# A change to a kernel

A Trainium2 kernel in raw Bass. Each change is traced through the code before it is run; then its result is given, and at the end why.

## The inputs

From the reference program:

~~~python
kernel_name = 'mk_xattn_seq_d4_seqx_r4_0c6d8c'
~~~

The reference program's inputs, by name, type and shape:

~~~text
x: float32 [2, 1024, 256]
ctx_1024: float32 [2, 77, 256]
mask_1xS2_bf0: bool [1, 77]
L0_xattn_norm1_scale: float32 [256]
L0_xattn_norm2_scale: float32 [256]
L0_xattn_Wq: float32 [256, 256]
L0_xattn_bq: float32 [256]
L0_xattn_Wk: float32 [256, 256]
L0_xattn_bk: float32 [256]
L0_xattn_Wv: float32 [256, 256]
L0_xattn_bv: float32 [256]
L0_xattn_Wz: float32 [256, 256]
L0_xattn_bz: float32 [256]
L0_xattn_Wgz: float32 [256, 256]
L0_xattn_bgz: float32 [256]
L0_xattn_Wgh: float32 [256, 256]
L0_xattn_bgh: float32 [256]
L0_xattn_Wg1: float32 [256, 64]
L0_xattn_bg1: float32 [64]
L0_xattn_Wg2: float32 [64, 256]
L0_xattn_bg2: float32 [256]
L0_xattn_Wgc1: float32 [256, 64]
L0_xattn_bgc1: float32 [64]
L0_xattn_Wgc2: float32 [64, 256]
L0_xattn_bgc2: float32 [256]
L0_xattn_Awq: float32 [256, 256]
L0_xattn_abq: float32 [256]
L0_xattn_Awk: float32 [256, 256]
L0_xattn_abk: float32 [256]
L0_xattn_Awv: float32 [256, 256]
L0_xattn_abv: float32 [256]
L0_xattn_Awo: float32 [256, 256]
L0_xattn_abo: float32 [256]
L0_xattn_Wf1: float32 [256, 1024]
L0_xattn_bf1: float32 [1024]
L0_xattn_Wf2: float32 [1024, 256]
L0_xattn_bf2: float32 [256]
L1_xattn_norm1_w: float32 [256]
L1_xattn_norm1_b: float32 [256]
L1_xattn_norm2_w: float32 [256]
L1_xattn_norm2_b: float32 [256]
L1_xattn_norm3_w: float32 [256]
L1_xattn_norm3_b: float32 [256]
L1_xattn_gamma1: float32 [256]
L1_xattn_gamma2: float32 [256]
L1_xattn_fc1_w: float32 [4, 256]
L1_xattn_fc1_b: float32 [4]
L1_xattn_fc2_w: float32 [256, 4]
L1_xattn_fc2_b: float32 [256]
L2_xattn_Wq: float32 [256, 256]
L2_xattn_bq: float32 [256]
L2_xattn_Wk: float32 [256, 256]
L2_xattn_bk: float32 [256]
L2_xattn_Wv: float32 [256, 256]
L2_xattn_bv: float32 [256]
L2_xattn_Wo: float32 [256, 256]
L2_xattn_ln_gamma: float32 [256]
L2_xattn_ln_beta: float32 [256]
L3_xattn_m_norm_w: float32 [256]
L3_xattn_in_proj_w: float32 [256, 1288]
L3_xattn_conv_w: float32 [768, 4]
L3_xattn_conv_b: float32 [768]
L3_xattn_dt_bias: float32 [8]
L3_xattn_A_log: float32 [8]
L3_xattn_D_skip: float32 [8]
L3_xattn_gnorm_w: float32 [512]
L3_xattn_out_proj_w: float32 [512, 256]
L3_xattn_ca_ln_w: float32 [256]
L3_xattn_ca_ln_b: float32 [256]
L3_xattn_Wq: float32 [256, 256]
L3_xattn_Wk: float32 [256, 256]
L3_xattn_Wv: float32 [256, 256]
L3_xattn_Wo: float32 [256, 256]
~~~

## The kernel

This version passes the check below. Parts that the changes do not touch are left out, as marked.

~~~python
# ... lines 1 to 3 stand in the diff
from concourse import mybir
F32 = mybir.dt.float32
BF16 = mybir.dt.bfloat16
I32 = mybir.dt.int32
U8 = mybir.dt.uint8
ALU = mybir.AluOpType
ACT = mybir.ActivationFunctionType
AX = mybir.AxisListType
P = 128
B, S, D, M = 2, 1024, 256, 77
DC = D // P
T = 512
J = S // T
SUB = T // P
# ... lines 18 to 27 left out
    vec, at = {}, 0
# ... lines 29 to 51 left out
CONST = {"ident": (0, 128), "mean": (128, 256), "last": (256, 384),
         "future": (396, 524), "ones": (524, 652), "steep": (390, 391), "eps6": (652, 653), "eps5": (653, 654), "neg": (660, 661), "sel": (661, 665), "half": (665, 667), "head": (667, 675), "row": (675, 678), "same": (678, 806), "copy": (806, 934), "pick": (934, 938), "unit": (938, 942), "later": (942, 943), "first": (943, 944)}
NCONST = 944
NPARTS = 6
def constants():
# ... lines 57 to 60 left out
    put("ident", np.eye(P))
# ... lines 62 to 75 left out
    put("half", (p[:, None] // 16 % 2 == np.arange(2)) * 16 ** -0.5)
# ... lines 77 to 84 left out
    put("first", r < 12)
# ... lines 86 to 93 left out
def xattn_stack_kernel(nc, xT, ctxT, mask, maskc, vecs, m0, m1, m2, rows6, consts, outT):
    vcol, nvec, mats, sizes = layout()
    with ExitStack() as ctx:
# ... lines 97 to 99 left out
        SHARED = (
            (("count", 1), ("q3b_mm", 1), ("sel_mm", J)),
# ... lines 102 to 109 left out
            (("g", 8 * (SWEEPS_BF + SWEEPS_F + 1)), ("dme0", 8)),
            (("z", 4 * J), ("dme1", 8)),
            (("zg", 4 * J), ("ldt", 1), ("dtx0", 8)),
            (("okc", 4), ("dtx1", 8)),
            (("dd", 4), ("dm0", 8)),
# ... lines 115 to 132 stand in the diff
            (("b1_pn", B * J), ("x41", J)),
            (("d_ln", 2 * B), ("ef0", 2 * J)),
            (("d_r", 2 * B), ("ef1", 2 * J)),
            (("b1_ex", B * J), ("xs0", J)),
            (("b1_pt", B * J), ("xs1", J)),
# ... lines 138 to 141 left out
        before, home = {}, {}
# ... lines 143 to 148 left out
        for names in STARTED.values():
# ... lines 150 to 154 left out
        def sem(name):
            name = home.get(name, name)
            if name not in sems:
                sems[name] = ctx.enter_context(nc.semaphore(name))
            return sems[name]
        def after(name, n):
            return sem(name), n + before.get(name, 0)
        X = sb("X", [P, DC, B, S])
# ... lines 163 to 173 left out
        IR = sb("IR", [P, B * J, SUB])
# ... lines 175 to 177 left out
        ps = ctx.enter_context(nc.psum_tensor("ps", [P, 8, 512], F32))
        def cn(name, rows=P):
            return CN[0:rows, CONST[name][0]:CONST[name][1]]
# ... lines 181 to 249 left out
        MXP = [VB[:, b * 1024:b * 1024 + T].rearrange("p (s n) -> p s n", s=SUB) for b in range(B)]
# ... lines 251 to 256 left out
        KEPT = sb("KEPT", [P, DC * B * M + 2 * D + 2 * P + B * 32])
        NXS = KEPT[:, 0:DC * B * M].rearrange("p (c n) -> p c n", c=DC)
        ECA, ECB = (KEPT[:, DC * B * M + k * D:DC * B * M + (k + 1) * D] for k in range(2))
# ... lines 260 to 277 left out
        UTK = c4r.take(SUB, P)
        USR = c4r.take(B, S)
        YSR = c4r.take(B, S)
        MN = c4r.take(B, SUB * J)
        assert c4r.at <= lower
        PE1 = [PX[n][:, 0:8 * T] for n in range(2)]
# ... lines 284 to 296 stand in the diff
        PT1 = [a[0:M, 0, :] for a in XC1]
        c7 = Carver(0)
        XBW = XBC * (T + TAPS - 1)
        xb = [c7.take(XBW) for _ in range(B)]
# ... lines 301 to 326 left out
        XT, WX, SE, YT = ([xb[b][:, k:k + 512] for b in range(B)] for k in (1024, 1536, 2048, 2560))
        LAM, ETR, DTR, LR = (ef[0][:, k * T:(k + 1) * T] for k in range(4))
        WR, RR = (ef[1][:, k * T:(k + 1) * T] for k in range(2))
        WM, EEN = (VB[:, k * T:(k + 1) * T].rearrange("p (s n) -> p s n", s=SUB) for k in range(2))
# ... lines 331 to 346 left out
        class Chain:
# ... lines 348 to 357 left out
            def turn(self):
# ... lines 359 to 363 left out
        def mm(out, lhsT, rhs, first=True, last=True):
            return nc.tensor.matmul(out, lhsT, rhs, start=first, stop=last)
# ... lines 366 to 373 left out
        def bc(a, n, axis):
            a = a.unsqueeze(axis)
            shape = list(a.shape)
            shape[axis] = n
            return a.broadcast_to(shape)
# ... lines 379 to 384 left out
        def rows(q):
            return slice(32 * q, 32 * q + 32)
# ... lines 387 to 425 left out
        def norm_dve(dve, p, j, src, rt, out, mean, xc=None, sq=None, units=BS, at=bank, between=None, then=None):
            if mean:
                for b in units:
                    nc.vector.tensor_tensor(sq[b][:, 0, :], src(b)[:, 0], src(b)[:, 1], ALU.add).then_inc(sem("norm_sum"), 1)
                for b in units:
                    dve.wait_ge(*after("norm_mean", CENTRED[p] + n2(j, b)))
                    nc.vector.tensor_tensor(xc[b], src(b), bc(at(b, 0), DC, 1), ALU.subtract).then_inc(sem("norm_xc"), 1)
# ... lines 433 to 437 left out
            for b in units:
                dve.wait_ge(*after("norm_rt", NORMS[p] + n2(j, b)))
                nc.vector.tensor_tensor(out(b), xc[b] if mean else src(b), bc(rt[b], DC, 1), ALU.mult).then_inc(sem("norm_xn"), 1)
# ... lines 441 to 453 left out
        def prep_act(act, p):
            act.wait_ge(*after("kv_vp", LAYER[p] + 1))
            if PARTS[p] == 1:
                nc.scalar.activation(VS[:, 0, :, :].rearrange("m b n -> m (b n)"), ps[0:M, V_BANK[p], :], ACT.Copy).then_inc(sem("kv_vs"), 1)
                return
            act.wait_ge(*after("vz", 1))
            for k in range(2):
                half = slice(16 * k, 16 * k + 16)
# ... lines 462 to 464 left out
        def prep_dve(dve, p, bias):
            for g in range(2):
                keys = ps[:, K_BANK[p] + g, 0:B * M]
                dve.wait_ge(*after("kv_kp", 2 * LAYER[p] + g + 1))
                if p == "a3":
                    nc.vector.scalar_tensor_tensor(out=KF[:, 0, g, :, :], in0=keys.rearrange("p (b m) -> p b m", b=B), scalar=32 ** -0.5,
                                                   in1=bc(KEEP[:, :], B, 1), op0=ALU.mult, op1=ALU.mult).then_inc(sem("kv_kb"), 1)
                for k in range(PARTS[p]) if p != "a3" else ():
                    nc.vector.tensor_scalar(KF[:, k, g, :, :].rearrange("p b m -> p (b m)"), keys, v(bias, g),
                                            32 ** -0.5 if PARTS[p] == 1 else cn("half")[:, k:k + 1], ALU.add, ALU.mult).then_inc(sem("kv_kb"), 1)
# ... lines 475 to 511 left out
                    last = nc.tensor.transpose(bank(b, 0)[:, s * P:(s + 1) * P], MXP[b][:, s, :], cn("ident"))
# ... lines 513 to 563 left out
        def maxima_dve(dve, p, j, second=None):
            for i, (g, k) in enumerate(key_sets(p)):
                for b in BS:
# ... lines 567 to 570 left out
                    nc.vector.tensor_reduce(where[:, :, :, i] if PARTS[p] == 1 else where[:, :, 2 * k:2 * k + 2, 2 * g:2 * g + 2],
                                            ps[:, 4 * b:4 * b + 4, 0:HALF].rearrange("p r (s m) -> p r s m", m=M), AX.X, ALU.max, negate=True).then_inc(sem("att_mx"), 1)
# ... lines 573 to 597 left out
        def mamba_order():
            for j in range(J):
# ... lines 600 to 623 left out
                for s in range(SUB):
# ... lines 625 to 634 left out
        def xs(b, j):
            return X[:, :, b, tj(j)]
        @block.sync
        def _(sp):
# ... lines 639 to 654 left out
            with sp.Fori(0, J) as j:
                for b in BS:
                    sp.wait_ge(*after("y", n2(j, b)))
                    sp.dma_start(outT[:, :, b, tj(j)], X[:, :, b, tj(j)]).then_inc(sem("st"), 16)
            sp.wait_ge(*after("st", 16 * B * J))
        @block.gpsimd
        def _(pool):
            nc.gpsimd.dma_start(X[:, :, :, :].rearrange("p c b s -> p (c b s)"), xT).then_inc(sem("ld_x"), 16)
# ... lines 663 to 671 left out
            def shares(q):
                pool.wait_ge(*after("b1_ri", q + 1))
                pr = PR[q % B][q // B][:, 0:4, 0:M]
                nc.gpsimd.tensor_tensor(pr, pr, bc(RS[:, q % B, q // B, 0:4], M, 2), ALU.mult).then_inc(sem("b1_pn"), 1)
# ... lines 676 to 678 left out
            nc.gpsimd.memset(MX4.rearrange("p t n -> p (t n)"), 0.0).then_inc(sem("mz"), 1)
# ... lines 680 to 682 left out
            for k in range(2):
                nc.gpsimd.memset(ONE2[:, k, 16 * k:16 * k + 16], 1.0).then_inc(sem("oz"), 1)
            for q in UNITS[B:]:
                shares(q)
            for mo in range(DC):
# ... lines 688 to 694 stand in the diff
                nc.gpsimd.memset(STATE[b], 0.0).then_inc(sem("m0"), 1)
            h3 = lambda a: a.rearrange("p (h n) -> p h n", h=HM)
            for piece, b, j, s in mamba_order():
                if piece == "s1":
                    q = B * j + b
                    pool.wait_ge(*after(of("dtx", b), 4 * j + s + 1))
                    nc.gpsimd.tensor_tensor(h3(WX[b]), h3(XT[b]), bc(WM[:, s, 32 * q:32 * q + HM], PD, 2), ALU.mult).then_inc(sem(of("wx", b)), 1)
            for b in BS:
                pool.wait_ge(*after(of("y7", b), SUB * J))
            nc.gpsimd.memset(VB[:, 0:B * 1024], 0.0).then_inc(sem("mz"), 1)
        @block.tensor
        def _(pe):
            pe.wait_ge(*after("ld_cn", 16))
            def spare(to, n):
                mm(ps[:, to, 0:n], cn("ident"), CN[:, 0:n])
            for n in range(3):
                spare(0, T)
# ... lines 712 to 722 left out
            for c in range(DC):
                last = nc.tensor.transpose(ps[:, 6, c * P:(c + 1) * P], F6C[:, c * P:(c + 1) * P], cn("ident"))
            last.then_inc(sem("s_mm"), 1)
            pe.wait_ge(*after("e6", 1))
            for c in range(DC):
                last = nc.tensor.transpose(ps[:, 7, c * P:(c + 1) * P], E6[:, c * P:(c + 1) * P], cn("ident"))
# ... lines 729 to 733 left out
            for n in range(2):
                spare(3, T)
            wk_, wz = w("WkT", 2), w("WzT", 2)
            for j in range(J):
                for b in BS:
# ... lines 739 to 753 left out
                    for t, to in ((FT6, 6), (ET6, 7)):
                        for c in range(DC):
                            last = mm(ps[:, to, 0:P], t[:, c, :], t[:, c, :], c == 0, c == DC - 1)
# ... lines 757 to 783 left out
                for b in BS:
                    pe.wait_ge(*after("gg", n2(j, b)))
                    for k, (lo, mo, to) in enumerate(((0, 0, 3), (0, 1, 1), (64, 0, 0), (64, 1, 2))):
                        if k == 2:
                            pe.wait_ge(*after("zg", nk(j, 4, 2 * b + 1)))
                        mm(bank(b, to), WA[lo:lo + 64, mats["Wg2c"][1] + mo * P:mats["Wg2c"][1] + (mo + 1) * P], GG[b][lo:lo + 64, :]).then_inc(sem("gam_mm"), 1)
# ... lines 790 to 832 left out
            def counted():
                pe.wait_ge(*after("okc", 2 * B))
                mm(ps[0:1, 1, T - 8:T - 4], cn("ones")[:, 0:1], OKC[:, :]).then_inc(sem("count"), 1)
# ... lines 836 to 892 left out
            def scores1(q, at):
                b, span = part_of(q)
# ... lines 895 to 905 left out
                    last = nc.tensor.transpose(at[0:M, s * P:(s + 1) * P], PR[q % B][q // B][:, s, 0:M], cn("ident"))
                last.then_inc(sem("b1_tr"), 1)
            def mlp(j):
                items = MLP[j]
                for i in range(len(items) + 1):
                    for b in BS:
                        at = bank(b, i % 2)
                        if i >= 2 and i < len(items):
                            read = items[i - 2]
# ... lines 915 to 922 left out
                            else:
                                pe.wait_ge(*after("ff", nk(j, 16, 2 * read + b)))
# ... lines 925 to 964 left out
            for n in range(2):
                spare(0, T)
# ... lines 967 to 972 left out
            spare(3, T)
            spare(3, 256)
# ... lines 975 to 980 left out
            spare(3, 256)
# ... lines 982 to 984 left out
            spare(1, T)
            spare(1, T)
            spare(1, 192)
            for q in UNITS[B:]:
                turned1(q, bank1(q, 1))
            for q in UNITS:
                pe.wait_ge(*after("b1_pt", q + 1))
                last = mm(ps[rows(q), 0, :], NF[0:M, q % B, :], PT1[q])
# ... lines 993 to 1001 left out
            spare(2, 256)
            pe.wait_ge(*after("u5", 1))
            mm(ps[:, 3, :], G6, U5).then_inc(sem("wu_mm"), 1)
            spare(2, 448)
            pe.wait_ge(*after("wu", 1))
            mm(ps[:, 4, :], cn("same"), WU).then_inc(sem("var_mm"), 1)
            def linear(mo, to):
                for q in UNITS:
                    last = mm(ps[:, to + q, :], ECA[rows(q), mo * P:(mo + 1) * P], U5[rows(q)])
                last.then_inc(sem("e_mm"), 1)
            spare(2, 384)
            pe.wait_ge(*after("v_ln", 1))
            linear(0, 4)
            spare(2, 256)
            pe.wait_ge(*after("q3c", 1))
            pe.wait_ge(*after("u6", 1))
            for s in range(SUB):
                last = nc.tensor.transpose(ps[:, 1, s * P:(s + 1) * P], U6[:, s * P:(s + 1) * P], cn("ident"))
            last.then_inc(sem("ut_mm"), 1)
            spare(2, 448)
            pe.wait_ge(*after("ut", 1))
            for q in UNITS:
                mm(ps[:, q, :], cn("copy")[rows(q)], U6[rows(q)]).then_inc(sem("rep_mm"), 1)
            pe.wait_ge(*after("xev", 1))
# ... lines 1026 to 1062 stand in the diff
                    k = 4 * i + g
                    last = mm(ps[rows(g), KEEPS[n], :], UTK[:, g, 32 * (B * i + b):32 * (B * i + b) + 32], PE1[n % 2][:, k * T:(k + 1) * T], i == 0, i == 1)
                last.then_inc(sem("o6_mm"), 1)
            def den(n):
                pe.wait_ge(*after("o6c", n + 1))
                mm(ps[:, KEEPS[n], :], cn("row")[:, 1:2].broadcast_to([P, P]), O6[n]).then_inc(sem("den_mm"), 1)
            def output(n):
                pe.wait_ge(*after("oo", n + 1))
# ... lines 1071 to 1132 stand in the diff
            queries2(0, [0])
            den(3)
            pe.wait_ge(*after("x2", 6))
            queries2(0, [1])
            output(3)
            pe.wait_ge(*after("x2", 4 * B))
# ... lines 1139 to 1145 left out
            def first_squares(g):
                for b in BS:
# ... lines 1148 to 1150 left out
                    else:
                        pe.wait_ge(*after("ra_sqs", b + 1))
                        mm(bank(0, 2 + b), cn("mean"), SQA[b][:, 0, :]).then_inc(sem("ra_ms"), 1)
# ... lines 1154 to 1173 left out
            for piece, b, j, s in mamba_order():
# ... lines 1175 to 1177 left out
                if piece == "in":
# ... lines 1179 to 1181 left out
                    elif k == 0 and b == 0:
                        pe.wait_ge(*after("ra_xn", 1))
                    elif k == 0:
                        pe.wait_ge(*after("ra_xn", 2))
# ... lines 1186 to 1228 left out
                elif piece == "rows":
# ... lines 1230 to 1232 left out
                    pe.wait_ge(sem("rows"), 1)
                    pe.wait_ge(*after(of("iev", 1), 6))
                    for k in range(SUB):
                        last = nc.tensor.transpose(ps[:, 6, k * P:(k + 1) * P], LR[:, k * P:(k + 1) * P], cn("ident"))
# ... lines 1237 to 1239 left out
                        last = nc.tensor.transpose(ps[:, 5, k * P:(k + 1) * P], WR[:, k * P:(k + 1) * P], cn("ident"))
                    last.then_inc(sem("rows_mm"), 1)
                    pe.wait_ge(sem("ltm"), 1)
                    mm(ps[:, 7, :], cn("last"), RN[0]).then_inc(sem("een_mm"), 1)
                elif piece == "sel":
                    pe.wait_ge(sem("lparts"), 1)
                    pe.wait_ge(sem("ld_sel"), 16)
                    if j:
                        pe.wait_ge(*after(of("y7", 0), SUB * j))
# ... lines 1249 to 1295 left out
                        last = nc.tensor.transpose(bank(b, 0)[:, c * P:(c + 1) * P], CV[b][:, c, sub], cn("ident"))
                    last.then_inc(sem(of("xt_mm", b)), 1)
                    nc.tensor.transpose(bank(b, 1)[:, 0:P], CV[b][:, 4, sub], cn("ident"))
# ... lines 1299 to 1324 left out
                elif piece == "out":
                    pe.wait_ge(*after(of("y7", b), SUB * j + SUB))
# ... lines 1327 to 1373 left out
        def _(act):
            act.wait_ge(*after("ld_cn", 16))
            act.wait_ge(*after("ld_vec", 16))
            def squares1(q):
                b, span = part_of(q)
                nc.scalar.activation(SQR1[q], X[:, :, b, span], ACT.Square).then_inc(sem("norm_sq"), 1)
# ... lines 1380 to 1394 left out
            for t, k in ((FT6, 6), (ET6, 7)):
                act.wait_ge(*after("s_mm", k - 5))
                nc.scalar.activation(t, ps[:, k, 0:DC * P].rearrange("p (c n) -> p c n", c=DC), ACT.Copy).then_inc(sem("ft6"), 1)
# ... lines 1398 to 1400 left out
            nc.scalar.activation(GS, ps[:, 7, 0:P], ACT.Copy, scale=D ** -0.5).then_inc(sem("g6"), 1)
# ... lines 1402 to 1405 left out
            for j in range(J):
# ... lines 1407 to 1414 left out
                for b in BS:
                    act.wait_ge(*after("z", nk(j, 4, 2 * b + 1)))
                    nc.scalar.activation(Z16[:, :, b, tj(j)], Z[:, :, b, tj(j)], ACT.Copy).then_inc(sem("z16"), 1)
# ... lines 1418 to 1427 left out
                for b in BS:
                    for k, (dst, bias, to) in enumerate(((GB[b][:, 0], v("bg2", 0), 3), (GB[b][:, 1], v("bg2", 1), 1),
                                                         (SQ[b][:, 0], v("bgc2", 0), 0), (SQ[b][:, 1], v("bgc2", 1), 2))):
                        act.wait_ge(*after("gam_mm", nk(j, 8, 4 * b + k)))
                        nc.scalar.activation(dst, bank(b, to), ACT.Sigmoid, bias=bias).then_inc(sem("gam"), 1)
# ... lines 1433 to 1439 left out
            def gates(j, to=UG, between=None):
                for q in range(2 * B):
# ... lines 1442 to 1444 left out
                    for mo in range(DC):
                        act.wait_ge(*after("hm", nk(j, 8, 2 * q + mo)))
                        act.wait_ge(*after("h", nk(j, 8, 4 + 2 * q + mo)))
                        nc.scalar.activation(to[b][mo], bank(b, 2 * jj + mo), ACT.Sigmoid).then_inc(sem("g"), 1)
# ... lines 1449 to 1475 left out
            for n, (b, mo) in enumerate(AHEAD):
                act.wait_ge(*after("vx_mm", n + 1))
                act.wait_ge(*after("h", 8 * (SWEEPS_BF + SWEEPS_F + 1) + 6 + 2 * b))
                nc.scalar.activation(VX[b][:, mo, :], bank(b, mo), ACT.Copy).then_inc(sem("vx"), 1)
# ... lines 1480 to 1502 left out
            def weighted(q):
                b, span = part_of(q)
                act.wait_ge(*after("norm_xn", NORMS["l1"] + q + 1))
                for c in range(DC):
                    nc.scalar.activation(X[:, c, b, span], XC1[q][:, c, :], ACT.Identity, bias=v("l1b2", c), scale=v("l1w2", c)).then_inc(sem("f"), 1)
# ... lines 1508 to 1511 left out
            def turned1(q, at):
                act.wait_ge(*after("b1_tr", q + 1))
                nc.scalar.activation(PT1[q], at[0:M, :], ACT.Copy).then_inc(sem("b1_pt"), 1)
            def mlp(j):
                for i, item in enumerate(MLP[j]):
                    if item in ("square", "scores"):
                        nc.scalar.preload_act_table_set("natural_log_exp_and_others")
                    for b in BS:
# ... lines 1520 to 1526 left out
                        elif item == "turned":
# ... lines 1528 to 1546 left out
            for q in UNITS[B:]:
                b, span = part_of(q)
                act.wait_ge(*after("norm_xn", NORMS["l1"] + q + 1))
                nc.scalar.activation(X[:, 0, b, span], XC1[q][:, 0, :], ACT.Identity, bias=v("l1b2", 0), scale=v("l1w2", 0)).then_inc(sem("f"), 1)
# ... lines 1551 to 1555 left out
            act.wait_ge(*after("h4_mm", 1))
            nc.scalar.activation(U5, ps[:, 0, :], ACT.Gelu, bias=v("fc1b")).then_inc(sem("h4"), 1)
            nc.scalar.preload_act_table_set("natural_log_exp_and_others")
            nc.scalar.activation(cb("A"), v("alog"), ACT.Exp).then_inc(sem("expa"), 1)
            act.wait_ge(*after("var_mm", 1))
# ... lines 1561 to 1570 stand in the diff
                b, span = part_of(q)
                act.wait_ge(*after("rep_mm", q + 1))
                nc.scalar.activation(USR[:, b, span], ps[:, q, :], ACT.Copy).then_inc(sem("us"), 1)
            for q in UNITS[B:]:
# ... lines 1575 to 1584 stand in the diff
                nc.scalar.activation(RD[n], ps[:, KEEPS[n], :], ACT.Ln).then_inc(sem("d_ln"), 1)
                act.wait_ge(*after("d_ln", n + 1))
                nc.scalar.activation(RD[n], RD[n], ACT.Exp, scale=-1.0).then_inc(sem("d_r"), 1)
            for n in range(2 * B):
                if n == 1:
# ... lines 1590 to 1598 stand in the diff
                for b in BS:
                    for mo in range(DC):
                        act.wait_ge(*after("q2_mm", nk(j, 4, 2 * b + mo)))
                        if j == 0 and b and mo:
                            act.wait_ge(*after("x2_mm", 4 * B))
                        nc.scalar.activation(QS[b][:, mo, :], bank(b, 2 * j + mo), ACT.Identity, bias=v("bq2", mo)).then_inc(sem("att_q"), 1)
            def first_roots(g, b):
                for u in BS:
# ... lines 1607 to 1612 left out
                    elif b == 0:
                        act.wait_ge(*after("ra_ms", u + 1))
# ... lines 1615 to 1625 left out
            for piece, b, j, s in mamba_order():
                n = 4 * j + s
                if piece == "in":
# ... lines 1629 to 1640 left out
                    nc.scalar.activation(XB[b][:, k, TAPS - 1:], inbank(b, j, k), ACT.Copy)
# ... lines 1642 to 1652 left out
                elif piece == "sq":
                    act.wait_ge(*after("x3", 4 * J))
                    for u in BS:
                        nc.scalar.activation(SQ7[u], X[:, :, u, T:2 * T], ACT.Square).then_inc(sem("norm_sq"), 1)
# ... lines 1657 to 1667 left out
                elif piece == "rows":
                    prep_act(act, "a3")
                    act.wait_ge(sem("rows_mm"), 1)
                    nc.scalar.activation(RN[0], ps[:, 6, :], ACT.Copy).then_inc(sem("ltm"), 1)
# ... lines 1672 to 1675 left out
                elif piece == "sel":
# ... lines 1677 to 1679 left out
                    nc.scalar.activation(AE[j], ps[:, 3, :], ACT.Identity, bias=cn("first"), scale=cn("later")).then_inc(sem("ab"), 1)
# ... lines 1681 to 1700 left out
                elif piece == "s1":
# ... lines 1702 to 1711 left out
                    nc.scalar.activation(XT[b], bank(b, 0), ACT.Copy).then_inc(sem(of("dtx", b)), 1)
                    act.wait_ge(*after(of("g7_mm", b), n + 1))
                    nc.scalar.activation(BT[b], bank(b, 1)[:, 0:P], ACT.Copy).then_inc(sem(of("bt", b)), 1)
# ... lines 1715 to 1719 left out
                elif piece == "out":
                    act.wait_ge(*after(of("y7", b), SUB * j + SUB))
# ... lines 1722 to 1748 left out
        def _(dve):
# ... lines 1750 to 1757 left out
            TT(CXC, CX[:, :, :], bc(ps[:, 4, 0:B * M], DC, 1), ALU.subtract).then_inc(sem("cn_xc"), 1)
# ... lines 1759 to 1761 left out
            def normed1(q):
                b, span = part_of(q)
                dve.wait_ge(*after("norm_rt", NORMS["r1"] + q + 1))
                TT(XN[:, :, b, span], X[:, :, b, span], bc(RTR1[q], DC, 1), ALU.mult).then_inc(sem("norm_xn"), 1)
# ... lines 1766 to 1845 left out
            def sweep(j, dst, gate=lambda q: UGB[q % B], opg=OPG, z=Z, aa=AAB, gz=GZB, between=None, last=False):
                for q in range(2 * B + 1):
                    if q == 2 and between:
                        between()
                    if q >= 1:
                        jj, b = (q - 1) // B, (q - 1) % B
                        span = slice(1, T + 1)
# ... lines 1853 to 1855 left out
                        half = slice(jj * T, (jj + 1) * T)
# ... lines 1857 to 1859 left out
                        for mo in range(DC):
                            first = dst[:, mo, b, 0, T * jj:T * jj + 1]
                            nc.vector.tensor_tensor_scan(dst[:, mo, b, jj, span], aa[b][:, mo, :], gz[b][:, mo, :],
                                                         first, ALU.mult, ALU.add).then_inc(sem("h"), 1)
# ... lines 1864 to 1877 left out
            def counted():
                dve.wait_ge(*after("count", 1))
# ... lines 1880 to 1905 left out
            def added0(j):
                for b in BS:
                    for mo in range(DC):
                        xd = X[:, mo, b, tj(j)]
# ... lines 1910 to 1916 left out
            def normed0(j):
                if j == 0:
                    dve.wait_ge(*after("wf1", 2))
                for b in BS:
                    dve.wait_ge(*after("norm_rt", NORMS["r2"] + n2(j, b)))
                    TT(XCM[j][b], xs(b, j), bc(RTB[b], DC, 1), ALU.mult).then_inc(sem("norm_xn"), 1)
            def mlp_added(j):
                for b in BS:
                    dve.wait_ge(*after("f2_mm", n2(j, b)))
                    for mo in range(DC):
                        xd = X[:, mo, b, tj(j)]
                        ins = STT(out=xd, in0=bank(b, 2 + mo), scalar=v("bf2", mo), in1=xd, op0=ALU.add, op1=ALU.add)
                    ins.then_inc(sem("x1"), 1)
            def weighted1(q):
                b, span = part_of(q)
                dve.wait_ge(*after("norm_xn", NORMS["l1"] + q + 1))
                TS(X[:, 1, b, span], XC1[q][:, 1, :], v("l1w2", 1), v("l1b2", 1), ALU.mult, ALU.add).then_inc(sem("fd"), 1)
            def context1(units, at, between=None, then=None):
                dve.wait_ge(*after("x1", units[-1] + 1))
                norm_dve(dve, "l1", 0, lambda q: X[:, :, part_of(q)[0], part_of(q)[1]], RT1, lambda q: XC1[q], True, XC1, SQ1, units, at("mean"), between, then)
                for q in units:
# ... lines 1938 to 1940 left out
                    ch.link(nc.vector.tensor_reduce(MX[:, b, k, 0:4], sc, AX.X, ALU.max, negate=True))
                    TT(PR[b][k][:, 0:4, 0:M], sc, bc(MX[:, b, k, 0:4], M, 2), ALU.add).then_inc(sem("b1_sh"), 1)
                for q in units:
                    dve.wait_ge(*after("b1_ex", q + 1))
                    b, k = q % B, q // B
                    ch.link(nc.vector.tensor_reduce(RS[:, b, k, 0:4], PR[b][k][:, 0:4, 0:M], AX.X, ALU.add))
                    nc.vector.reciprocal(RS[:, b, k, 0:4], RS[:, b, k, 0:4]).then_inc(sem("b1_ri"), 1)
            def ahead_added(*at):
                if at in ((), (0, 1)):
                    for n, (b, mo) in enumerate(AHEAD):
                        dve.wait_ge(*after("vx", n + 1))
                        xd = X[:, mo, b, tj(0)]
                        ins = TT(xd, xd, VX[b][:, mo, :], ALU.add)
# ... lines 1954 to 1965 left out
            TS(NEG3[:, :].rearrange("p (h m) -> p h m", h=4), bc(KEEP[:, :], 4, 1), cn("neg"), None, ALU.mult)
# ... lines 1967 to 1990 left out
            for q in UNITS[B:]:
                b, span = part_of(q)
                dve.wait_ge(*after("rep_mm", q + 1))
                nc.vector.tensor_copy(USR[:, b, span], ps[:, q, :]).then_inc(sem("us"), 1)
            for q in UNITS[:B]:
                b, span = part_of(q)
                dve.wait_ge(*after("rep_mm", B * J + q + 1))
                TS(YSR[:, b, span], ps[:, 4 + q, :], cn("row")[:, 2:3], None, ALU.add).then_inc(sem("ys"), 1)
            for c in range(4):
                TS(w("Wout", 4)[:, c, :], w("Wout", 4)[:, c, :], v("gnw", c), None, ALU.mult)
            def maxima(i, at):
                dve.wait_ge(*after("p1", i + 1))
                nc.vector.tensor_reduce(MN[:, 0, 2 * i:2 * i + 2], ps[:, at:at + 4, :].rearrange("p (t k) n -> p t (k n)", t=2), AX.X, ALU.max,
# ... lines 2004 to 2021 stand in the diff
            def scaled(n):
                dve.wait_ge(*after("d_r", n + 1))
                dve.wait_ge(*after("o6c", n + 1))
                TT(O6[n], O6[n], RD[n], ALU.mult).then_inc(sem("oo"), 1)
            def added(n):
                b, half = n // 2, n % 2
# ... lines 2028 to 2047 stand in the diff
            kept(2)
            added(1)
            scaled(2)
            added(2)
            kept(3)
            scaled(3)
            added(3)
            dve.wait_ge(*after("x2", 4 * B))
            dve.wait_ge(*after("mz", 3))
            def added2(j):
                for b in BS:
                    for mo in range(DC):
                        xd = X[:, mo, b, tj(j)]
                        dve.wait_ge(*after("o2_mm", nk(j, 4, 2 * b + mo)))
                        STT(out=xd, in0=bank(b, mo), scalar=cb("xb2", mo), in1=xd, op0=ALU.add, op1=ALU.add).then_inc(sem("o2"), 1)
                dve.wait_ge(*after("o2", nk(j, 4, 3)))
            def weighted2(j):
                for b in BS:
                    dve.wait_ge(*after("norm_xn", NORMS["x3"] + n2(j, b)))
                    for c in range(DC):
                        TS(X[:, c, b, tj(j)], XC[b][:, c, :], v("lg2", c), v("lb2", c), ALU.mult, ALU.add).then_inc(sem("x3"), 1)
# ... lines 2069 to 2072 left out
            def first_normed():
                for b in BS:
                    dve.wait_ge(*after("norm_rt", NORMS["x3"] + b + 1))
                    TT(XC[b], XC[b], bc(RT2[b], DC, 1), ALU.mult).then_inc(sem("norm_xn"), 1)
                weighted2(0)
                dve.wait_ge(*after("x3", 4))
                for b in BS:
                    ins = TT(SQA[b], X[:, :, b, 0:T], X[:, :, b, 0:T], ALU.mult)
# ... lines 2081 to 2089 left out
            for b in BS:
                TT(SQ2[b][:, 0, :], X[:, 0, b, tj(0)], X[:, 1, b, tj(0)], ALU.add).then_inc(sem("norm_sum"), 1)
            for b in BS:
                dve.wait_ge(*after("norm_mean", CENTRED["x3"] + b + 1))
                TT(XC[b], xs(b, 0), bc(bank(b, 0), DC, 1), ALU.subtract).then_inc(sem("norm_xc"), 1)
            attn_dve(dve, "a2", 1, first_sums, None, first_normed)
            for b in BS:
                dve.wait_ge(*after("ra_rt", b + 1))
                TT(XN3[b], X[:, :, b, 0:T], bc(RTA[b], DC, 1), ALU.mult).then_inc(sem("ra_xn"), 1)
# ... lines 2099 to 2101 left out
            TS(IDB, cn("ident"), 1.0, None, ALU.mult)
# ... lines 2103 to 2106 left out
            def conv(b, j, first):
                dve.wait_ge(*after(of("iev", b), 10 * j + first + 2))
                if first == 4 and j == 0:
# ... lines 2110 to 2118 left out
            def sums3(j):
                for u in BS:
                    TT(SQL[u][:, 0, :], X[:, 0, u, tj(j)], X[:, 1, u, tj(j)], ALU.add).then_inc(sem("norm_sum"), 1)
            def centred3(j):
                for u in BS:
                    dve.wait_ge(*after("norm_mean", CENTRED["l3"] + n2(j, u)))
                    TT(XL[u], xs(u, j), bc(bank(0, 2 + u), DC, 1), ALU.subtract).then_inc(sem("norm_xc"), 1)
# ... lines 2126 to 2132 left out
            def scaled3(j):
                for u in BS:
                    dve.wait_ge(*after("norm_rt", NORMS["l3"] + n2(j, u)))
                    TT(XL[u], XL[u], bc(RTL[u], DC, 1), ALU.mult).then_inc(sem("norm_xn"), 1)
# ... lines 2137 to 2146 left out
            for piece, b, j, s in mamba_order():
# ... lines 2148 to 2168 left out
                elif piece == "xq":
                    for u in BS:
                        dve.wait_ge(*after("norm_rt", NORMS["r3"] + u + 1))
                        TT(XN3[B + u], X[:, :, u, T:2 * T], bc(RT7[u], DC, 1), ALU.mult).then_inc(sem("norm_xn"), 1)
                elif piece == "dt":
# ... lines 2174 to 2184 left out
                    ins.then_inc(sem("rows"), 1)
                    dve.wait_ge(sem("rows"), 1)
# ... lines 2187 to 2190 left out
                    TT(WR.rearrange("p (s n) -> p s n", s=SUB), nls, lr[:, :, P - 1:P].broadcast_to([P, SUB, P]), ALU.add).then_inc(sem("led"), 1)
# ... lines 2192 to 2199 left out
                elif piece == "s2":
                    dve.wait_ge(*after(of("dme", b), n + 1))
                    TT(DM[b], DM[b], bc(bank(b, 1)[:, P:2 * P], HM, 1), ALU.mult).then_inc(sem(of("dm", b)), 1)
# ... lines 2203 to 2220 left out
                elif piece == "out":
# ... lines 2222 to 2228 left out
                    for mo in range(DC):
                        xd, t = X[:, mo, b, j * T:(j + 1) * T], (YT[b], SE[b])[mo]
# ... lines 2231 to 2234 left out
            def output3(j):
                for b in BS:
                    for mo in range(DC):
                        xd = X[:, mo, b, tj(j)]
# ... lines 2239 to 2325 left out
~~~

## The check

Each version is built for the chip and then run in the instruction-level simulator with its race detector on. The run must end, and the outputs must be finite and agree with the reference within bounds. A version can fail by a data race, a semaphore race, a deadlock, NaN or inf, wrong values, a read of memory that it has not written, or a refusal by the build. The simulator fills memory that was never written with NaN and refuses most reads of bytes that still belong to an earlier tile.

## Change 1, to the kernel above

~~~diff
--- before.py
+++ after.py
@@ -1,3 +1,4 @@
+import itertools
 from contextlib import ExitStack
 import numpy as np
 import concourse.bass as bass
@@ -115,18 +116,18 @@
             (("xr", B * J), ("dtr", 1), ("dm1", 8)),
             (("wf1", 2), ("wx0", 8)),
             (("ad", 4), ("iev0", 10 * J)),
-            (("p1", 12), ("g7_mm0", 8)),
+            (("p1", 14), ("g7_mm0", 8)),
             (("rep_mm", 8), ("ra_sqs", B), ("g7_mm1", 8)),
-            (("mn", 12), ("ra_ms", B), ("s70", 8)),
+            (("mn", 14), ("ra_ms", B), ("s70", 8)),
             (("us", 4), ("ra_ln", B), ("s71", 8)),
             (("ys", 4), ("ra_rt", B), ("yr0", 8)),
-            (("p2", 18), ("ra_xn", B), ("yr1", 8)),
-            (("mx4", B), ("y70", 8)),
-            (("mr_mm", B), ("y71", 8)),
+            (("p2", 20), ("ra_xn", B), ("yr1", 8)),
+            (("mx4", 2 * B), ("y70", 8)),
+            (("mr_mm", 2 * B), ("y71", 8)),
             (("o6c", 2 * B), ("cv0", 6 * J)),
             (("oo", 2 * B), ("cv1", 6 * J)),
-            (("um", B), ("wx1", 8)),
-            (("p2e", 18), ("iev1", 10 * J)),
+            (("um", 2 * B), ("wx1", 8)),
+            (("p2e", 20), ("iev1", 10 * J)),
             (("e_mm", 2), ("o6_mm", 4 * B), ("dm_mm0", 8)),
             (("den_mm", 2 * B), ("dm_mm1", 8)),
             (("b1_ri", B * J), ("x40", J)),
@@ -284,13 +285,9 @@
         XE = [PX[1][:, mo * 4 * T:(mo + 1) * 4 * T] for mo in range(DC)]
         O6 = [QS[n // 2][:, n % 2, :] for n in range(2 * B)]
         RD = [XC[n // 2][:, n % 2, :] for n in range(2 * B)]
-        TILES = {0: ((0, 2, 0), (2, 3, 2), (3, 5, 0), (5, 6, 2), (6, 8, 0)),
-                 1: ((0, 2, 0), (2, 3, 2), (3, 5, 0), (5, 6, 2), (6, 8, 0)),
-                 2: ((0, 2, 0), (2, 4, 4), (4, 6, 0), (6, 8, 4)),
-                 3: ((0, 2, 0), (2, 4, 4), (4, 6, 0), (6, 8, 4))}
-        DONE = (0, 5, 10, 14, 18)
+        TILES = ((0, 2, 0), (2, 3, 2), (3, 5, 0), (5, 6, 2), (6, 8, 0))
         KEEPS = (3, 3, 3, 7)
-        OUTS = (2, 6)
+        OUTS = ((4, 6), (4, 6), (4, 6), (2, 6))
         MX4 = VB[:, 0:J * SUB * P].rearrange("p (t n) -> p t n", n=P)
         XC1, SQ1 = XC + QS, ST + [PT[b][:, 0:2] for b in range(B)]
         RT1 = RTB + [PT[b][:, 2] for b in range(B)]
@@ -688,7 +685,7 @@
                 pool.wait_ge(*after("xev", mo + 1))
                 xd = X[:, mo, :, :].rearrange("p b (h t) -> p h b t", h=J)
                 nc.gpsimd.tensor_tensor(xd, xd, XE[mo].rearrange("p (h b t) -> p h b t", h=J, b=B), ALU.add).then_inc(sem("xe"), 1)
-            pool.wait_ge(*after("um", B))
+            pool.wait_ge(*after("um", 2 * B))
             nc.gpsimd.memset(VB[:, 0:B * 1024], 0.0).then_inc(sem("mz"), 1)
             pool.wait_ge(*after("x3", 4 * J))
             for b in BS:
@@ -1026,37 +1023,46 @@
             for q in UNITS:
                 mm(ps[:, 4 + q, :], GS[rows(q)], U6[rows(q)]).then_inc(sem("rep_mm"), 1)
             pe.wait_ge(*after("us", B * J))
-            spare(0, T)
-            spare(0, 256)
-            def maxima(i, to, times=1):
-                for g in tuple(range(4)) * times:
+            linear(1, 0)
+            turn = itertools.count()
+            def strip():
+                return rows(next(turn) % 4)
+            def maxima(i, to):
+                for g in range(4):
                     t, half = 2 * i + g // 2, g % 2
-                    last = mm(ps[:, to + g, :], USR[rows(g), 0, t * P:(t + 1) * P], YSR[rows(g), 0, half * T:(half + 1) * T])
+                    r = strip()
+                    last = mm(ps[:, to + g, :], USR[r, 0, t * P:(t + 1) * P], YSR[r, 0, half * T:(half + 1) * T])
                 last.then_inc(sem("p1"), 1)
-            def maxima1(t):
-                if t >= 2:
-                    pe.wait_ge(*after("mn", t + 3))
-                for half in range(2):
-                    g = 2 * (t % 2) + half
-                    last = mm(ps[:, 4 + g, :], USR[rows(g), 1, t * P:(t + 1) * P], YSR[rows(g), 1, half * T:(half + 1) * T])
+            def maxima1(t, times=1):
+                b, k = t // 8, t % 8
+                if t >= 6:
+                    pe.wait_ge(*after("mn", t - 3))
+                strips = (strip(), strip())
+                for n in range(2 * times):
+                    half, r = n % 2, strips[n % 2]
+                    last = mm(ps[:, 4 + 2 * (t % 2) + half, :], USR[r, b, k * P:(k + 1) * P], YSR[r, b, half * T:(half + 1) * T])
                 last.then_inc(sem("p1"), 1)
-            def turned(b, to):
-                pe.wait_ge(*after("mx4", b + 1))
-                for t in range(SUB * J):
-                    last = nc.tensor.transpose(ps[:, to + t // 4, (t % 4) * P:(t % 4 + 1) * P], MX4[:, t, :], cn("ident"))
+            def turned(n):
+                pe.wait_ge(*after("mx4", n + 1))
+                if n:
+                    pe.wait_ge(*after("p2e", 5 * n - 1))
+                for t in range(SUB):
+                    last = nc.tensor.transpose(ps[:, 2 if n else 0, t * P:(t + 1) * P], MX4[:, 4 * (n % 2) + t, :], cn("ident"))
                 last.then_inc(sem("mr_mm"), 1)
-            def weights(n, m, read):
+            def weights(n, m):
                 b, half = n // 2, n % 2
-                first, past, to = TILES[n][m]
-                if read:
-                    pe.wait_ge(*after("p2e", read))
+                first, past, to = TILES[m]
+                if m < 2:
+                    pe.wait_ge(*after("um", n + 1))
+                if m != 1 and n + m:
+                    pe.wait_ge(*after("p2e", 5 * n + max(0, m - 1)))
                 for k in range(first, past):
-                    g = k % 4
-                    last = mm(ps[:, to + k - first, :], YSR[rows(g), b, k * P:(k + 1) * P], USR[rows(g), b, half * T:(half + 1) * T])
+                    r = strip()
+                    last = mm(ps[:, to + k - first, :], YSR[r, b, k * P:(k + 1) * P], USR[r, b, half * T:(half + 1) * T])
                 last.then_inc(sem("p2"), 1)
             def values(n, i):
                 b = n // 2
-                pe.wait_ge(*after("p2e", DONE[n + 1] if i else DONE[n] + (3 if n < 2 else 2)))
+                pe.wait_ge(*after("p2e", 5 * n + (5 if i else 3)))
                 if i == 0 and n in (1, 2):
                     pe.wait_ge(*after("d_ln", n))
                 for g in range(4):
@@ -1071,62 +1077,62 @@
                 for mo in range(DC):
                     if n:
                         pe.wait_ge(*after("x2", 2 * (n - 1) + mo + 1))
-                    mm(ps[:, OUTS[mo], :], ECB[:, mo * P:(mo + 1) * P], O6[n]).then_inc(sem("x2_mm"), 1)
+                    mm(ps[:, OUTS[n][mo], :], ECB[:, mo * P:(mo + 1) * P], O6[n]).then_inc(sem("x2_mm"), 1)
             def queries2(j, batches):
                 lin_pe(pe, "q2_mm", j, w("Wq2", 2), lambda b, c: X[:, c, b, tj(j)], (2 * j, 2 * j + 1), None, batches)
             pe.wait_ge(*after("ys", B * J))
             maxima(0, 4)
-            maxima(1, 0, 2)
+            pe.wait_ge(*after("xev", 2))
+            maxima(1, 0)
             pe.wait_ge(*after("mn", 1))
-            maxima(2, 4, 2)
-            pe.wait_ge(*after("mn", 2))
-            maxima(3, 0, 2)
-            pe.wait_ge(*after("mn", 3))
-            linear(1, 4)
-            pe.wait_ge(*after("mn", 4))
-            turned(0, 0)
-            pe.wait_ge(*after("xev", 2))
-            maxima1(0)
-            maxima1(1)
-            pe.wait_ge(*after("um", 1))
-            weights(0, 0, 0)
-            weights(0, 1, 0)
-            maxima1(2)
-            weights(0, 2, 1)
-            maxima1(3)
-            weights(0, 3, 2)
-            maxima1(4)
+            maxima1(4, 2)
+            maxima1(5, 2)
+            turned(0)
+            maxima1(6)
+            weights(0, 0)
+            weights(0, 1)
+            maxima1(7)
+            weights(0, 2)
+            maxima1(8)
+            weights(0, 3)
+            maxima1(9)
             values(0, 0)
-            weights(0, 4, 3)
-            maxima1(5)
-            weights(1, 0, 5)
-            weights(1, 1, 4)
-            maxima1(6)
+            weights(0, 4)
+            turned(1)
             values(0, 1)
-            weights(1, 2, 6)
-            maxima1(7)
+            maxima1(10)
+            weights(1, 0)
+            weights(1, 1)
+            maxima1(11)
+            weights(1, 2)
             den(0)
-            weights(1, 3, 7)
-            turned(1, 4)
+            maxima1(12)
+            weights(1, 3)
             values(1, 0)
-            weights(1, 4, 8)
+            maxima1(13)
+            weights(1, 4)
+            turned(2)
             values(1, 1)
-            pe.wait_ge(*after("um", 2))
-            weights(2, 0, 10)
-            weights(2, 1, 0)
+            maxima1(14)
+            weights(2, 0)
+            weights(2, 1)
+            maxima1(15)
+            weights(2, 2)
             den(1)
-            weights(2, 2, 11)
+            weights(2, 3)
+            values(2, 0)
+            weights(2, 4)
+            turned(3)
+            values(2, 1)
             output(0)
-            weights(2, 3, 12)
-            values(2, 0)
-            weights(3, 0, 13)
-            values(2, 1)
-            weights(3, 1, 14)
+            weights(3, 0)
+            weights(3, 1)
             output(1)
+            weights(3, 2)
             den(2)
-            weights(3, 2, 15)
-            weights(3, 3, 16)
+            weights(3, 3)
             values(3, 0)
+            weights(3, 4)
             output(2)
             values(3, 1)
             pe.wait_ge(*after("x2", 2))
@@ -1561,10 +1567,10 @@
             nc.scalar.activation(VR, ps[:, 4, :], ACT.Ln, bias=cn("eps5")).then_inc(sem("v_ln"), 1)
             act.wait_ge(*after("v_ln", 1))
             nc.scalar.activation(VR, VR, ACT.Exp, scale=-0.5).then_inc(sem("v_r"), 1)
-            def linear(mo):
+            def linear(mo, at):
                 act.wait_ge(*after("e_mm", mo + 1))
-                nc.scalar.activation(XE[mo], ps[:, 4:8, :].rearrange("p q n -> p (q n)"), ACT.Copy).then_inc(sem("xev"), 1)
-            linear(0)
+                nc.scalar.activation(XE[mo], ps[:, at:at + 4, :].rearrange("p q n -> p (q n)"), ACT.Copy).then_inc(sem("xev"), 1)
+            linear(0, 4)
             act.wait_ge(*after("ut_mm", 1))
             nc.scalar.activation(UTK.rearrange("p s n -> p (s n)"), ps[:, 1, :], ACT.Copy).then_inc(sem("ut"), 1)
             for q in UNITS[:B]:
@@ -1575,10 +1581,10 @@
                 b, span = part_of(q)
                 act.wait_ge(*after("rep_mm", B * J + q + 1))
                 nc.scalar.activation(YSR[:, b, span], ps[:, 4 + q, :], ACT.Identity, bias=cn("row")[:, 2:3]).then_inc(sem("ys"), 1)
-            linear(1)
+            linear(1, 0)
             def weights(n, m):
-                first, past, to = TILES[n][m]
-                act.wait_ge(*after("p2", DONE[n] + m + 1))
+                first, past, to = TILES[m]
+                act.wait_ge(*after("p2", 5 * n + m + 1))
                 nc.scalar.activation(PE1[n % 2][:, first * T:past * T], ps[:, to:to + past - first, :].rearrange("p k n -> p (k n)"), ACT.Exp).then_inc(sem("p2e"), 1)
             def den(n):
                 act.wait_ge(*after("den_mm", n + 1))
@@ -1590,9 +1596,9 @@
                     act.wait_ge(*after("xe", 2))
                 elif n:
                     act.wait_ge(*after("o6_mm", 2 * n - 2))
-                for m in range(len(TILES[n])):
+                for m in range(len(TILES)):
                     weights(n, m)
-                    if n and m == (2 if n == 1 else 1):
+                    if n and m == 2:
                         den(n - 1)
             den(3)
             def queries2(j):
@@ -2004,18 +2010,22 @@
                                         negate=True).then_inc(sem("mn"), 1)
             def maxima1(t):
                 at = 4 + 2 * (t % 2)
-                dve.wait_ge(*after("p1", t + 5))
-                nc.vector.tensor_reduce(MN[:, 1, t:t + 1], ps[:, at:at + 2, :].rearrange("p k n -> p (k n)"), AX.X, ALU.max, negate=True).then_inc(sem("mn"), 1)
-            def turned(b):
-                dve.wait_ge(*after("mn", 8 * b + 4))
-                if b == 0:
+                dve.wait_ge(*after("p1", t - 1))
+                nc.vector.tensor_reduce(MN[:, t // 8, t % 8:t % 8 + 1], ps[:, at:at + 2, :].rearrange("p k n -> p (k n)"), AX.X, ALU.max, negate=True).then_inc(sem("mn"), 1)
+            def turned(n):
+                b, half = n // 2, n % 2
+                dve.wait_ge(*after("mn", 4 * n + 2))
+                if n == 0:
                     dve.wait_ge(*after("mz", 2))
-                else:
-                    dve.wait_ge(*after("mr_mm", 1))
-                nc.vector.tensor_copy(MX4.rearrange("p t (g n) -> p t g n", g=4)[:, :, :, 6], bc(MN[:, b, :], 4, 2)).then_inc(sem("mx4"), 1)
-            def lowered(b, at):
-                dve.wait_ge(*after("mr_mm", b + 1))
-                TT(USR[:, b, :], USR[:, b, :], ps[:, at:at + 2, :].rearrange("p k n -> p (k n)"), ALU.add).then_inc(sem("um"), 1)
+                elif n > 1:
+                    dve.wait_ge(*after("mr_mm", n - 1))
+                nc.vector.tensor_copy(MX4[:, 4 * half:4 * half + 4].rearrange("p t (g n) -> p t g n", g=4)[:, :, :, 6],
+                                      bc(MN[:, b, 4 * half:4 * half + 4], 4, 2)).then_inc(sem("mx4"), 1)
+            def lowered(n):
+                b, half = n // 2, n % 2
+                dve.wait_ge(*after("mr_mm", n + 1))
+                span = USR[:, b, half * T:(half + 1) * T]
+                TT(span, span, ps[:, 2 if n else 0, :], ALU.add).then_inc(sem("um"), 1)
             def kept(n):
                 dve.wait_ge(*after("o6_mm", 2 * n + 2))
                 nc.vector.tensor_copy(O6[n], ps[:, KEEPS[n], :]).then_inc(sem("o6c"), 1)
@@ -2028,20 +2038,31 @@
                 for mo in range(DC):
                     xd = X[:, mo, b, half * T:(half + 1) * T]
                     dve.wait_ge(*after("x2_mm", 2 * n + mo + 1))
-                    TT(xd, ps[:, OUTS[mo], :], xd, ALU.add).then_inc(sem("x2"), 1)
-            for i in range(4):
-                maxima(i, 4 * (i % 2 == 0))
+                    TT(xd, ps[:, OUTS[n][mo], :], xd, ALU.add).then_inc(sem("x2"), 1)
+            maxima(0, 4)
+            maxima(1, 0)
             turned(0)
-            lowered(0, 0)
-            for t in range(6):
-                maxima1(t)
-            kept(0)
-            for t in range(6, 8):
+            maxima1(4)
+            lowered(0)
+            for t in range(5, 8):
                 maxima1(t)
             turned(1)
-            lowered(1, 4)
+            maxima1(8)
+            lowered(1)
+            maxima1(9)
+            kept(0)
+            maxima1(10)
+            maxima1(11)
+            turned(2)
+            maxima1(12)
+            lowered(2)
+            maxima1(13)
+            kept(1)
+            maxima1(14)
+            maxima1(15)
+            turned(3)
             scaled(0)
-            kept(1)
+            lowered(3)
             dve.wait_ge(*after("xe", 2))
             scaled(1)
             added(0)
~~~

### Trace

1. Hunks in order.
- `import itertools`.
- SHARED counts: p1/mn 12→14, p2/p2e 18→20, mx4/mr_mm/um 2→4.
- One TILES table for all n (banks 0-1, 2, 0-1, 2, 0-1); DONE removed; OUTS per n: (4,6), and (2,6) for n=3.
- Pool: VB memset waits um 4.
- PE helpers: `linear(1, 0)` moves ahead into banks 0-3; strips come from a counter; maxima1 covers t=4..15; turned/weights work per half batch; outputs use OUTS[n].
- PE order rewritten.
- ACT: linear takes a bank; weights counts by 5n+m; den follows m==2.
- DVE: maxima1, turned, lowered per half; added uses OUTS[n]; order rewritten.

2. Counts. p1: two maxima plus twelve maxima1 = 14; mn the same. p2 and p2e: 4 x 5 = 20. mx4, mr_mm and um: n=0..3, four each. All equal SHARED, so the second names of each pair keep a correct base. `pool.wait_ge(*after("um", 2 * B))` is 4, so wx1 increments start after um is full.

3. `linear(1, 0)`. Do banks 0-3 still hold rep_mm data? `after("us", B * J)` stands just before it and is the full total from both copying engines. ACT reads the banks after e_mm 2 into XE[1]. PE `maxima(0, 4)` follows ys 4, so banks 4-7 have been read. `maxima(1, 0)` follows xev 2, so ACT has left 0-3. ACT still issues linear(1) after its ys copies. It no longer waits indirectly for mn 3, but printed DVE work between ys and maxima touches Wout only. Other tenants of PX[1] stand in omitted lines; the printed order gives no conflict.

4. maxima1. Tile t=4: banks 4,5 after mn 1, p1=3; DVE waits p1 t-1=3 and makes mn=3. t=5: banks 6,7, read by maxima(0), also covered by mn 1; p1=4. t=6: waits mn 3, exactly the reduction of t=4, banks 4,5. t=10: waits mn 7 = tile 8. t=15: waits mn 12 = tile 13, p1=14. Each pair of banks is free when written. With times=2, `strips[n % 2]` is fixed before the loop, so both writes to a bank come from the same row strip. Could changing strips collide in PSUM? The Trainium skill's PSUM page says different row tiles must not write one bank at once. Within maxima, maxima1 and weights each bank gets one strip, and the next writer of a bank waits for its reader. That closes it.

5. Do all strips hold the same factors? USR comes from `cn("copy")[rows(q)]`; batch-1 maxima1 used YSR of all strips, and old weights used every strip for full USR halves. Choosing the same r for both operands of a product is consistent with replicated strips. The constants' lines are omitted, but old maxima and weights used different strips for different blocks of the same factor. No wrong value is shown.

6. MX4 and turned. DVE turned(n) waits mn 4n+2: 2, 6, 10, 14, the last tile of each half (maxima(1), tiles 7, 11, 15). n=0 waits for the memset, and n=1 inherits that on DVE. n=2 overwrites tiles 0-3 after mr_mm 1; n=3 overwrites 4-7 after mr_mm 2. n=1 writes tiles 4-7 while PE may transpose 0-3: disjoint. The shapes of `bc(MN[:, b, 4 * half:4 * half + 4], 4, 2)` and the destination are both [128,4,4].

7. Bank of turned. n=0 writes bank 0 after mx4 1, which follows mn 2. n=1 writes bank 2 after `5 * n - 1` = p2e 4, the evacuation of weights(0,3). n=2: p2e 9; n=3: p2e 14, the same tile each time. Lowered reads `2 if n else 0`, matching.

8. Does lowered change USR that maxima still needs? lowered(0) writes batch 0 columns 0:512, read by maxima(0) and (1), already finished; tiles 4..7 read columns 512:1024. lowered(1) follows mn 6. lowered(2) writes batch 1 half 0 while tiles 12, 13 read half 1. lowered(3) follows mn 14. Disjoint or ordered in every case. weights m=0 waits um n+1 before reading the lowered half.

9. weights banks. (0,0): banks 0,1; lowered(0) left bank 0 by um 1, bank 1 has been free since mn 2. (0,1): bank 2, free since mn 2. (0,2): p2e 1; (0,3): p2e 2; (0,4): p2e 3. (1,0): p2e 5, after weights(0,4). (1,1): bank 2 after um 2, last used by turned(1). (3,4): p2e 18 = weights(3,2). ACT waits p2 5n+m+1, matching.

10. values: i=0 needs blocks 0..3; tiles 0-2 cover 0..4, so 5n+3 suffices, and i=1 waits 5n+5. Bank 3 for n=0 was reduced at mn 2; n=1,2 wait d_ln n. n=3 uses bank 7, last read by tile 15; PE passed mx4 4, hence mn 14. Groups occupy separate quadrants, and nothing writes the bank between i=0 and i=1. PE1[1] is XE's memory: ACT waits xe 2. n=2,3 wait o6_mm 2 and 4.

11. Outputs. output(0) to banks 4,6 comes after turned(3), so tiles 14, 15 are reduced. output(1), (2) wait the previous x2. Batch 1's query in banks 4,5 waits x2 6, so output(2) is drained; output(3) uses bank 2, whose last reader is covered by p2e 20 in values(3,1), and bank 6 after x2 6. Batch 0's query in banks 0,1 also follows p2e 20.

12. Deadlock walk. DVE: maxima(0), maxima(1), turned(0), tile 4, lowered(0). PE issues tiles 4, 5 and then turned(0), needing mn 1 and mx4 1: fine. Tile 6 needs mn 3, made before lowered(0). Tiles 7, 8, 9 need mn 4, 5, 6. turned(1) needs mx4 2, after tile 7. Then lowered(1), tile 9, kept(0): values(0,1) precedes PE tile 10. den(0) needs kept(0), before DVE tile 10. ACT den(0) follows weights(1,2), issued before it on PE; values(1,0) needs d_ln 1: fine.

13. Later trips. turned(2) needs mx4 3, after tile 11; tile 13 on PE precedes it with mn 10. kept(1) needs values(1,1), ahead of PE tile 14. den(1) needs o6c 2, given. values(2,0) needs d_ln 2; ACT den(1) follows weights(2,2): fine. turned(3) needs tile 15, issued before. DVE scaled(0), lowered(3), scaled(1), added(0): PE turned(3) and output(0) come in turn. den(2) needs kept(2), before added(1); output(1) precedes den(2). scaled(2) needs den(2), before output(2). values(3,1) then serves kept(3). No cycle.

14. Same-engine reads: turned reads MN behind explicit mn waits; lowered's USR input was consumed by PE work that the mr_mm wait covers. The narrowed TT has one PSUM input, legal for VectorE. Nothing new touches PSUM from Pool.

15. Weighing: no fault found. The riskiest access is turned(n) into bank 2 between exponential tiles, closed by `pe.wait_ge(*after("p2e", 5 * n - 1))` before it and by the um wait in weights m<2 after it. The residual doubt is aliasing in omitted lines. The forecast is a pass.

Verdict before the run: it passes the check (chance of passing: 90 in 100).

### Result

The version passed the check. It also gave the right result on a Trainium2 chip.

## Why change 1 passed

A near version failed with a data race:

~~~text
PsumBankConflict: PSUM bank conflict (core 0): Activation READ(ps) and the earlier DVE READ(ps) both use PSUM bank 4, partitions 0-31, and nothing orders them: the earlier instruction is DVE instruction #290 and engine Activation is only synchronized with DVE instructions through #289.
[cut]
~~~

From that version to this one:

~~~diff
--- before.py
+++ after.py
@@ -1038,6 +1038,7 @@
                 if t >= 6:
                     pe.wait_ge(*after("mn", t - 3))
+                strips = (strip(), strip())
                 for n in range(2 * times):
-                    half, r = n % 2, strip()
+                    half, r = n % 2, strips[n % 2]
                     last = mm(ps[:, 4 + 2 * (t % 2) + half, :], USR[r, b, k * P:(k + 1) * P], YSR[r, b, half * T:(half + 1) * T])
                 last.then_inc(sem("p1"), 1)
@@ -1567,8 +1568,8 @@
             act.wait_ge(*after("v_ln", 1))
             nc.scalar.activation(VR, VR, ACT.Exp, scale=-0.5).then_inc(sem("v_r"), 1)
-            def linear(mo):
+            def linear(mo, at):
                 act.wait_ge(*after("e_mm", mo + 1))
-                nc.scalar.activation(XE[mo], ps[:, 4:8, :].rearrange("p q n -> p (q n)"), ACT.Copy).then_inc(sem("xev"), 1)
-            linear(0)
+                nc.scalar.activation(XE[mo], ps[:, at:at + 4, :].rearrange("p q n -> p (q n)"), ACT.Copy).then_inc(sem("xev"), 1)
+            linear(0, 4)
             act.wait_ge(*after("ut_mm", 1))
             nc.scalar.activation(UTK.rearrange("p s n -> p (s n)"), ps[:, 1, :], ACT.Copy).then_inc(sem("ut"), 1)
@@ -1581,5 +1582,5 @@
                 act.wait_ge(*after("rep_mm", B * J + q + 1))
                 nc.scalar.activation(YSR[:, b, span], ps[:, 4 + q, :], ACT.Identity, bias=cn("row")[:, 2:3]).then_inc(sem("ys"), 1)
-            linear(1)
+            linear(1, 0)
             def weights(n, m):
                 first, past, to = TILES[m]
~~~

The place most likely to break is the moved `linear(1, 0)`, because PE now issues it before the `ys` copies are waited for. At that point DVE and ACT may still be reading banks 4-7 to build `YSR`.

PE writes the product to banks 0-3 after `pe.wait_ge(*after("us", B * J))`. ACT copies it out with `ps[:, at:at + 4, :]` at `linear(1, 0)`, so that read touches only banks whose `us` readers have finished. `maxima(0, 4)` and its DVE reduction keep to banks 4-7. `maxima(1, 0)` waits for `xev` 2 before it reuses 0-3.

The near version's ACT `linear(1)` still read `ps[:, 4:8, :]`. Its only wait, `e_mm` 2, reaches DVE through `us` 4, that is, through the last `us` copy, which is likely #289. The next PSUM read on DVE is the first `ys` copy, `ps[:, 4 + q, :]` with q = 0, in bank 4. It is likely #290, since the message names the bank but not the line. That read would also have copied the wrong banks; that effect is not reported. The `strips` lines of the diff mend something else, also not reported: with `times` at 2 the near version wrote each bank from two different row strips with no wait between them.

The rule comes from the message, and the Trainium skill's PSUM page agrees: two engines on one bank and quadrant collide, two reads included. The kernel before the change issued `linear(1, 4)` on PE only after `mn` 3, which puts every DVE `ys` read first.

The trace in hindsight. The deciding step is 3: it places the product in banks 0-3, has `us` 4 free them, and has `xev` 2 guard their reuse. It did not set ACT's read against the DVE `ys` reads of banks 4-7 as a pair; disjoint banks close that. Two remarks on overlap are false, though harmless. Step 6 lets PE transpose tiles 0-3 while `turned(1)` writes, but DVE has already waited for `mr_mm` 1 in `lowered(0)`. Step 8 lets tiles 12 and 13 read while `lowered(2)` writes, but PE issues both before `turned(2)`, whose `mr_mm` 3 that write awaits. The other counts and waits hold. Step 5 rested on omitted constants for equal strips, and step 3 on omitted tenants of `PX[1]`. The pass in the simulator and the right result on the chip settle both doubts for this kernel's inputs.

To carry over. When a PE product is moved earlier and to other PSUM banks, check that its evacuation reads the same new banks, and that no other engine can still be reading a bank it touches, reads against reads included.
